# A change to a kernel

A Trainium2 kernel in raw Bass. Each change is traced through the code before it is run; then its result is given, and at the end why.

## The kernel

This version passes the check below. Parts that the changes do not touch are left out, as marked.

~~~python
from contextlib import ExitStack
import numpy as np
import concourse.bass as bass
from concourse import mybir
ALU = mybir.AluOpType
ACT = mybir.ActivationFunctionType
F32 = mybir.dt.float32
F32R = mybir.dt.float32r
BF16 = mybir.dt.bfloat16
I32 = mybir.dt.int32
I16 = mybir.dt.int16
X_AXIS = mybir.AxisListType.X
N = 1250
D = 512
TP = 125
NT = N // TP
KC = D // 128
# ... lines 18 to 22 left out
NB = -(-N // BW)
NPAD = NB * BW
MW = N // 3 + 1
HEADS = 8
E0 = 8
E1 = 16
FF = 256
LN_EPS = 1e-5
EPS = 1e-6
UNIT = 2048
AT_AR = 0
AT_W1 = NT * NPAD
AT_W0 = AT_W1 + 2 * UNIT
AT_W = [AT_W0, AT_W1]
# ... lines 37 to 45 stand in the diff
         + [f"f{e}" for e in range(E0)]
         + ["q1", "k1", "v1", "g1", "p1", "g1b", "sh"])
ROWS = ["bk", "bv", "bo", "mg1", "mbe1", "mb2", "mg2", "mbe2", "bp0", "bl0", "g0", "be0",
        "bp1", "bl1", "g1", "be1", "bp2", "bl2", "gnnA", "gnnB", "gnnb2", "bproj", "bs2"]
NROW = 5
COLS = {"bq": 0, "mb1": 4, "fb1": 6, "bs1": 6 + 2 * E0}
NCOL = 8 + 2 * E0
# ... lines 53 to 58 stand in the diff
        self.free = 0
        self.a = 0
        self.d = 0
        self.stage = 0
        self.seq = 0
        self.unit = 0
        self.rows = 0
        self.dma = 0
        self.pa = 0
        self.pd = 0
def program(nc, A, out):
    ctx = ExitStack()
    with ctx:
        def sb(name, shape, dt=F32):
# ... lines 73 to 80 stand in the diff
        d_wt = nc.dram_tensor("d_wt", [NT, TP, N], F32).ap()
        ps = ctx.enter_context(nc.psum_tensor("ps", [128, 8, 512], F32))
        home = -(-nc.sbuf_base // 32) * 32
        arena = sb("arena", [128, ARENA])
        def at(word, k):
            return arena[:, word:word + k]
        def f32r_at(name, word, shape):
            return nc.alloc_sbuf_tensor_at(name, shape, F32R, offset=home + 4 * word, align_bytes=16)
        AR = at(AT_AR, NT * NPAD)
        wraw = at(AT_RAW, UNIT)
        R1 = at(AT_R1, NT * D)
        R2 = at(AT_R2, NT * D)
        XH = f32r_at("XH", AT_XX, [128, KC, N])
# ... lines 94 to 100 stand in the diff
        wL = [w[:, 1, :] for w in slots]
        V = sb("V", [128, 4, 512])
        rows = sb("rows", [128, NROW, D])
        BC = sb("BC", [128, 2, N])
        cols = sb("cols", [128, NCOL])
        wg = V[:, 0, 256:256 + KC * 24]
# ... lines 107 to 116 stand in the diff
        A2 = AR[:, NT * D:2 * NT * D]
        A3 = AR[:, 2 * NT * D:]
        A1t = A1[0:TP, :].rearrange("p (t d) -> p t d", t=NT)
        A2t = A2[0:TP, :].rearrange("p (t d) -> p t d", t=NT)
        A1c = A1[:, 0:KC * N].rearrange("p (k n) -> p k n", k=KC)
        A2c = A2[:, 0:KC * N].rearrange("p (k n) -> p k n", k=KC)
        CT = AR[0:TP, :].rearrange("p (t d) -> p t d", t=NT)
        _at = [0]
        def sm(k, n=1):
            a = small[:, _at[0]:_at[0] + k * n]
            _at[0] += k * n
            return a
        bnst = sm(6 * NT)
        mv = sm(2 * NT)
        std = sm(NT)
        rstd = sm(NT)
        t10 = sm(NT)
        u10 = sm(NT)
        rsum = sm(NT)
        rinv = sm(NT)
        valid = sm(NT)
        kvb = BC[:, 0, 0:512].rearrange("p (c e) -> p c e", c=KC)
        blkA = sm(KC * HEADS)
        blkB = sm(KC * HEADS)
        ksc = sm(KC)
        qsc = sm(KC)
        acc12 = sm(12)
        acc12b = sm(12)
# ... lines 145 to 173 stand in the diff
            _bc[0] += k
            return a
        tri = bc(TP)[0:TP, :]
        k128 = bc(NT)
        t8 = bc(E * E).rearrange("p (e f) -> p e f", e=E)
        i17 = bc(NS)
        pcol = bc(1)
        ntile = bc(E1)
        stile = bc(E1)
        etile = bc(E1)
        cnt16 = bc(E1)
        nk = bc(E1 * NT).rearrange("p (g k) -> p g k", k=NT)
        pp = bc(E1 * E).rearrange("p (g e f) -> p g e f", g=2, e=E)
        cmpE = bc(2 * NS * E).rearrange("p (g i e) -> p g i e", g=2, i=NS)
        exf = bc(2 * NS)
        exi = bc(2 * NS).bitcast(I32)
# ... lines 190 to 195 stand in the diff
        stg = [R1[:, (3 * MW) * i:(3 * MW) * (i + 1)] for i in range(2)]
        wst = [R1[0:TP, 6 * MW + 1280 * i:6 * MW + 1280 * (i + 1)].rearrange("p (t e) -> p t e", t=NT) for i in range(2)]
        win = [R1[0:TP, NPAD * i:NPAD * (i + 1)] for i in range(2)]
        wout = [R2[0:TP, N * i:N * (i + 1)] for i in range(2)]
# ... lines 200 to 245 left out
        w_used = sem("w_used")
        rows_loaded = sem("rows_loaded")
        in_loaded = sem("in_loaded")
        act_dma = sem("act_dma")
        out_stored = sem("out_stored")
# ... lines 251 to 259 left out
        zeroed = sem("zeroed")
        head_done = sem("head_done")
        bank_loaded = [sem(f"bank_loaded{g}") for g in range(2)]
        route_consts = sem("route_consts")
        onehot_ready = sem("onehot_ready")
        slot_ready = sem("slot_ready")
        tile_experts = sem("tile_experts")
        mT_ready = sem("mT_ready")
        pa_full = sem("pa_full")
        pa_free = sem("pa_free")
# ... lines 270 to 275 stand in the diff
        h_full = sem("h_full")
        h_ready = sem("h_ready")
        ht_full = sem("ht_full")
# ... lines 279 to 287 stand in the diff
            return ps[:, j % 8, :]
        def end_stage(eng, n, k=3):
            n.stage += 1
            eng.drain().then_inc(stage_done, 1)
            eng.wait_ge(stage_done, 3 * n.stage)
        def row(name, w=D, o=0):
            return rows[0:TP, ROW_SLOT[name], o:o + w]
        def heads_dot(pe, n, qT, blk, eps):
            j = n.full
            pe.wait_ge(psum_free, j - 7)
            for t in range(NT):
                o = bank(j)[0:TP, 8 * t:8 * t + 8]
                for c in range(KC):
                    b = blk[:, 8 * c:8 * c + 8]
                    last = pe.matmul(o, lhsT=qT[:, c, TP * t:TP * t + TP], rhs=b, start=c == 0,
                                     stop=(eps is None and c == KC - 1), skip_group_check=True)
                if eps is not None:
                    for c in range(KC):
                        last = pe.matmul(o, lhsT=epsc.to_broadcast([128, TP]), rhs=blk[:, 8 * c:8 * c + 8], start=False,
                                         stop=c == KC - 1, skip_group_check=True)
# ... lines 308 to 318 left out
        def weighted_sums(pe, n, which):
            j = n.full
            pe.wait_ge(psum_free, j - 7)
            for c in range(KC):
                for t in range(NT):
                    last = pe.matmul(bank(j)[:, 8 * c:8 * c + 8], lhsT=R1t[:, t, 128 * c:128 * c + 128],
                                     rhs=s80[which][0:TP, 8 * t:8 * t + 8], start=t == 0, stop=t == NT - 1,
                                     skip_group_check=True)
# ... lines 327 to 342 left out
        def graph_pe(pe, n):
# ... lines 344 to 349 left out
            pe.transpose(ps[0:2 * NB, 2, 0:NPAIR], bnd_v[0:NPAIR, :], ident[0:NPAIR, 0:NPAIR]).then_inc(turn_full, 1)
            pe.wait_ge(bounds_ready, 3)
            pe.transpose(ps[0:1, 3, 0:2 * NB], bnd_c[0:2 * NB, 0:1], ident[0:2 * NB, 0:2 * NB]).then_inc(turn_full, 1)
# ... lines 353 to 386 left out
        def graph_dve(dve, n, seq):
            dve.wait_ge(act_dma, 16 * 5)
            dve.tensor_copy(srcf, V[0:TP, 0, 0:NCH].bitcast(I32)).then_inc(dve_seq, 1)
            dve.tensor_copy(dstf, V[0:TP, 1, 0:NCH].bitcast(I32)).then_inc(dve_seq, 1)
# ... lines 391 to 394 left out
            dve.sem_inc(oh_used, 2)
# ... lines 396 to 400 left out
            dve.tensor_reduce(mm2[0:NPAIR, 0:1], ps[0:NPAIR, 0, 0:TP], X_AXIS, ALU.min).then_inc(dve_seq, 1)
            dve.tensor_reduce(mm2[0:NPAIR, 1:2], ps[0:NPAIR, 1, 0:TP], X_AXIS, ALU.max).then_inc(dve_seq, 1)
# ... lines 403 to 410 left out
            dve.tensor_tensor(bnd_a, bnd_a, bnd_b, ALU.mult).then_inc(dve_seq, 1)
            n.seq += 1
            dve.wait_ge(dve_seq, n.seq)
            dve.tensor_scalar(bnd_v[0:NPAIR, 0:NB], bnd_a, iota_c[:, 0:1], None, ALU.mult).then_inc(dve_seq, 1)
            dve.tensor_scalar(bnd_v[0:NPAIR, NB:2 * NB], bnd_a, iota_c[:, 1:2], None, ALU.mult).then_inc(dve_seq, 1)
            n.seq += 2
            dve.wait_ge(dve_seq, n.seq)
            dve.sem_inc(bounds_ready, 1)
            dve.wait_ge(turn_full, 2)
            dve.tensor_reduce(bnd_c[0:2 * NB, 0:1], ps[0:2 * NB, 2, 0:NPAIR], X_AXIS, ALU.max).then_inc(bounds_ready, 1)
# ... lines 421 to 432 left out
            dve.tensor_tensor(bnd_f[0:1, 0:NB], bnd_f[0:1, 0:NB], ps[0:1, 3, 0:NB], ALU.max).then_inc(dve_seq, 1)
# ... lines 434 to 467 left out
            for b in range(NB):
                lo = dve.value_load(bnd_i[0:1, NB + b:NB + b + 1], min_val=0, max_val=NPAIR - 2)
                hi = dve.value_load(bnd_i[0:1, b:b + 1], min_val=2, max_val=NPAIR)
                with dve.Fori(lo, hi) as pair:
                    for i in range(2):
# ... lines 473 to 475 left out
                        dve.scalar_tensor_tensor(
# ... lines 477 to 480 left out
                            ALU.is_equal, ALU.mult).then_inc(oh_ready, 1)
# ... lines 482 to 485 left out
        def graph_act(act, n):
            act.dma_start(V[0:TP, 0, 0:NCH].bitcast(I32), A["src"]).then_inc(act_dma, 16)
            act.dma_start(V[0:TP, 1, 0:NCH].bitcast(I32), A["dst"]).then_inc(act_dma, 16)
            act.dma_start(ew, A["ew"]).then_inc(act_dma, 16)
            act.dma_start(cols[:, :], A["cols"]).then_inc(act_dma, 16)
            act.dma_start(wg[:, :], A["wg"]).then_inc(act_dma, 16)
            n.dma += 5
            act.wait_ge(act_dma, 16 * n.dma)
# ... lines 494 to 552 left out
        def transpose_w_dve(dve, n):
            for t in range(NT):
                dve.wait_ge(win_loaded[t % 2], 16 * (t // 2 + 1))
                dve.tensor_reduce(rsum[0:TP, t:t + 1], win[t % 2][:, 0:N], X_AXIS, ALU.add).then_inc(dve_out, 1)
            n.full += 3 * NT
            n.free += 3 * NT
            n.d += NT
        @block.sync
        def _(sp):
# ... lines 562 to 568 stand in the diff
                sp.dma_start(wraw, A["units"][u]).then_inc(w_loaded, 16)
            def load_bank(g, e):
                u = len(UNITS) + E * g + e
                sp.dma_start(wbank[g][:, UNIT * e:UNIT * e + 2 * UNIT].rearrange("p (e w) -> p e w", e=2),
# ... lines 573 to 600 stand in the diff
            def const(ins):
                nonlocal made
                ins.then_inc(consts_ready, 1)
                made += 1
# ... lines 605 to 611 stand in the diff
            const(pool.memset(lneps, LN_EPS))
            const(pool.affine_select(out=ident[:, :], in_=ident[:, :], compare_op=ALU.not_equal, fill=1.0,
                                     base=0, pattern=[[-1, 128]], channel_multiplier=1))
            for h in range(2):
                for c in range(KC):
                    const(pool.memset(mask_h[64 * h:64 * h + 64, c, 2 * c + h:2 * c + h + 1], 1.0))
                const(pool.memset(mask_p[64 * h:64 * h + 64, 64 * h:64 * h + 64], 1.0))
            const(pool.iota(iota8[:, :], [[-1, 8]], base=8, channel_multiplier=0,
                            allow_small_or_imprecise_dtypes=True))
            const(pool.iota(iota_s, [[1, 3 * MW]], base=0, channel_multiplier=0))
            const(pool.iota(iota_d, [[1, NPAD]], base=0, channel_multiplier=0, allow_small_or_imprecise_dtypes=True))
            const(pool.iota(iota_b, [[BW, NB]], base=0, channel_multiplier=0, allow_small_or_imprecise_dtypes=True))
            const(pool.iota(iota_c[:, 0:1], [[1, 1]], base=1, channel_multiplier=1,
                            allow_small_or_imprecise_dtypes=True))
            const(pool.iota(iota_c[:, 1:2], [[1, 1]], base=NPAIR, channel_multiplier=-1,
                            allow_small_or_imprecise_dtypes=True))
            assert made == CONSTS
            pool.wait_ge(dve_seq, 4)
            pool.partition_all_reduce(smw[0:TP, 1:2], smw[0:TP, 0:1], TP, bass.bass_isa.ReduceOp.max)\
                .then_inc(pool_max, 1)
            pool.wait_ge(pool_max, 1)
            pool.tensor_scalar(smw[0:TP, 2:3], smw[0:TP, 1:2], 0.0, -1.0, ALU.max, ALU.mult).then_inc(max_ready, 1)
            for u in range(len(UNITS)):
                pool.wait_ge(w_loaded, 16 * (u + 1))
                if u >= 2:
                    pool.wait_ge(w_used, u - 1)
                pool.tensor_copy(wH[u % 2], wraw).then_inc(pool_seq, 1)
                pool.wait_ge(pool_seq, u + 1)
                pool.tensor_tensor(wL[u % 2], wraw, wH[u % 2].bitcast(F32),
                                   ALU.subtract).then_inc(w_ready, 1)
            pool.wait_ge(head_done, 1)
            pool.memset(tri, 1.0).then_inc(route_consts, 1)
            pool.memset(t8, 1.0).then_inc(route_consts, 1)
            pool.wait_ge(route_consts, 2)
            pool.affine_select(out=tri, in_=tri, compare_op=ALU.is_gt, fill=0.0, base=0, pattern=[[1, TP]],
                               channel_multiplier=-1).then_inc(route_consts, 1)
            pool.affine_select(out=t8, in_=t8, compare_op=ALU.is_gt, fill=0.0, base=0, pattern=[[1, E], [-1, E]],
                               channel_multiplier=0).then_inc(route_consts, 1)
            pool.iota(k128, [[ST, NT]], base=0, channel_multiplier=0,
                      allow_small_or_imprecise_dtypes=True).then_inc(route_consts, 1)
            pool.iota(i17, [[1, NS]], base=0, channel_multiplier=0,
# ... lines 653 to 676 stand in the diff
            def job(mms):
                j = n.full
                if j >= 8:
                    pe.wait_ge(psum_free, j - 7)
                last = None
                for i, (o, l, r) in enumerate(mms):
                    last = pe.matmul(o, lhsT=l, rhs=r, start=(i == 0), stop=(i == len(mms) - 1),
                                     skip_group_check=True)
# ... lines 685 to 690 left out
            def unit_done():
                n.unit += 1
                pe.drain().then_inc(w_used, 1)
# ... lines 694 to 740 left out
            def x_to_cols(src):
                turn(src)
                end()
# ... lines 744 to 750 left out
            x_to_cols(lambda t: R1t[:, t, :])
# ... lines 752 to 754 left out
            for _ in range(2):
                H_, L_ = unit()
                gemm_rows(XH, XL, KC, v4(H_), v4(L_), D)
# ... lines 758 to 762 left out
            for c in range(KC):
                for t in range(NT):
                    pe.matmul(bank(j)[:, 128 * c:128 * c + 128], lhsT=A2t[:, t, 128 * c:128 * c + 128],
                              rhs=R2t[:, t, 128 * c:128 * c + 128], start=t == 0, stop=t == NT - 1,
                              skip_group_check=True)
# ... lines 768 to 774 stand in the diff
            end()
            heads_dot(pe, n, A1c, blkA, None)
            rows_attn(pe, n, A1c)
            end()
            x_to_cols(lambda t: A2t[:, t, :])
            H_, L_ = unit()
            gemm_rows(XH, XL, KC, v4(H_), v4(L_), D)
# ... lines 782 to 785 left out
            x_to_cols(lambda t: R2t[:, t, :])
# ... lines 787 to 791 left out
            gemm_rows(HH, HL, 2, H_[:, 1024:2048].rearrange("p (k n) -> p k n", k=2),
                      L_[:, 1024:2048].rearrange("p (k n) -> p k n", k=2), D, hidden_ready)
# ... lines 794 to 839 left out
            pe.matmul(bank(n.full)[:, :], lhsT=lgs2[0:E0, :], rhs=b2f[0:E0, :], start=True, stop=True,
                      skip_group_check=True).then_inc(psum_full, 1)
# ... lines 842 to 891 left out
            for c in range(KC):
                for t in range(NT):
                    last = pe.matmul(bank(j)[:, 128 * c:128 * c + 128], lhsT=R1t[:, t, 128 * c:128 * c + 128],
                                     rhs=A2t[:, t, 128 * c:128 * c + 128], start=t == 0, stop=t == NT - 1,
                                     skip_group_check=True)
# ... lines 897 to 934 left out
            gemm_rows(HH, HL, 1, H_[:, 1536:2048].rearrange("p (k n) -> p k n", k=1),
                      L_[:, 1536:2048].rearrange("p (k n) -> p k n", k=1), D)
            unit_done()
# ... lines 938 to 944 stand in the diff
                    pe.wait_ge(pa_free, j - 3)
                n.pa += 1
                return ps[:, j % 4, :]
            def dve_bank():
                j = n.pd
                if j >= 4:
                    pe.wait_ge(pd_free, j - 3)
                n.pd += 1
                return ps[:, 4 + j % 4, :]
            o = dve_bank()
            for t in range(NT):
# ... lines 956 to 960 left out
                for i, (l, r) in enumerate(mms):
                    last = pe.matmul(o[0:TP, E1 * t:E1 * t + E1], lhsT=l, rhs=r, start=i == 0,
                                     stop=i == len(mms) - 1, skip_group_check=True)
# ... lines 964 to 968 left out
            for (c0, w) in CH:
                for m in range(2):
                    o = act_bank()
                    f = slice(128 * m, 128 * m + 128)
                    for k in range(KC):
                        pe.matmul(o[:, 0:w], lhsT=H1[:, k, f], rhs=XH[:, k, c0:c0 + w], start=k == 0, stop=False,
                                  skip_group_check=True)
                        pe.matmul(o[:, 0:w], lhsT=L1[:, k, f], rhs=XH[:, k, c0:c0 + w], start=False, stop=False,
                                  skip_group_check=True)
# ... lines 978 to 984 stand in the diff
            for t in range(1, NT):
                last = pe.matmul(o[0:TP, E1 * t:160], lhsT=ones[0:TP, 0:TP], rhs=lg[0:TP, 0:160 - E1 * t],
                                 start=False, stop=t == NT - 1, skip_group_check=True)
            last.then_inc(pd_full, 1)
            o = dve_bank()
            pe.matmul(o[:, 0:E1], lhsT=ones[0:TP, :], rhs=cnt16[0:TP, :], start=True, stop=True,
                      skip_group_check=True).then_inc(pd_full, 1)
            for (c0, w) in CH:
                o = act_bank()
                for t in range(c0 // TP, (c0 + w) // TP):
                    last = pe.transpose(o[0:E1, TP * t - c0:TP * t - c0 + TP], pr[0:TP, E1 * t:E1 * t + E1],
                                        ident[0:TP, 0:TP])
                last.then_inc(pa_full, 1)
            for t in range(NT):
# ... lines 999 to 1001 left out
                for k in range(2):
                    pe.matmul(o[0:TP, :], lhsT=HH[:, k, s], rhs=H2[:, k, :], start=k == 0, stop=False,
                              skip_group_check=True)
                    pe.matmul(o[0:TP, :], lhsT=HH[:, k, s], rhs=L2[:, k, :], start=False, stop=False,
                              skip_group_check=True)
                    pe.matmul(o[0:TP, :], lhsT=HL[:, k, s], rhs=H2[:, k, :], start=False, stop=False,
                              skip_group_check=True)
                if t == 0:
                    pe.wait_ge(mT_ready, 3)
                pe.matmul(o[0:TP, :], lhsT=mT[:, s], rhs=b2e, start=False, stop=True,
                          skip_group_check=True).then_inc(pd_full, 1)
            unit_done()
            pe.wait_ge(pa_free, n.pa)
            def rows_to_cols(q):
                pe.wait_ge(row_loaded[q % 3], 16 * (q // 3 + 1))
                if q >= 2:
                    pe.wait_ge(xt_ready, q - 1)
                for k in range(KC):
                    last = pe.transpose(ps[:, q % 2, 128 * k:128 * k + 128], xrow[q % 3][:, 128 * k:128 * k + 128],
                                        ident[:, :])
                last.then_inc(xt_full, 1)
            def hidden(q, e):
                g = q // NS
                o = ps[:, 2 + q % 2, 0:FF]
# ... lines 1026 to 1036 stand in the diff
                if q >= 2:
                    pe.wait_ge(ht_ready, q - 1)
                for k in range(2):
                    last = pe.transpose(ps[:, 4 + q % 2, 128 * k:128 * k + 128], hs[q % 2][:, 128 * k:128 * k + 128],
                                        ident[:, :])
                last.then_inc(ht_full, 1)
            def expert_out(q, e):
                pe.wait_ge(ht_ready, q + 1)
                if q >= 2:
                    pe.wait_ge(y_ready, q - 1)
                for k in range(2):
                    last = pe.matmul(ps[:, 6 + q % 2, :], lhsT=hT[q % 2][:, k, :],
                                     rhs=wbank[q // NS][:, bass.ds(e + 1024 + D * k, D)], start=k == 0, stop=k == 1,
                                     skip_group_check=True)
                last.then_inc(y_full, 1)
            pe.wait_ge(tile_experts, 1)
            def expert_of(q):
                return pe.value_load(exi[0:1, q:q + 1], min_val=0, max_val=(E - 1) * UNIT)
# ... lines 1055 to 1057 left out
            pe.wait_ge(bank_loaded[0], 16 * (E // 2))
            hidden(0, here)
            pe.wait_ge(pd_free, n.pd)
            for q in range(2 * NS):
# ... lines 1062 to 1064 left out
                if q + 1 < 2 * NS:
                    if q + 1 == NS:
                        pe.wait_ge(bank_loaded[1], 16 * (E // 2))
# ... lines 1068 to 1072 left out
        def _(act):
            n = Counts()
            def end():
                if n.rows:
                    act.wait_ge(rows_loaded, 16 * n.rows)
# ... lines 1078 to 1104 left out
            def norm():
                act.wait_ge(dve_out, n.d + 1)
                act.activation(std[0:TP, :], mv[0:TP, :].rearrange("p (t two) -> p t two", two=2)[:, :, 1],
                               ACT.Sqrt, bias=lneps[0:TP, :]).then_inc(act_out, 1)
                n.d += 1
                n.a += 1
# ... lines 1111 to 1129 left out
            act.dma_start(R1t, A["x"].rearrange("(t p) d -> p t d", p=TP)).then_inc(in_loaded, 16)
            load_rows("bk", "bv", "bo", "mg1", "mbe1")
            end()
            act.wait_ge(zeroed, 32)
# ... lines 1134 to 1168 left out
            act.dma_start(A1t, A["x"].rearrange("(t p) d -> p t d", p=TP)).then_inc(in_loaded, 16)
# ... lines 1170 to 1172 left out
            act.dma_start(d_acc, R2t).then_inc(act_dma, 16)
            act.dma_start(AR[0:TP, :], d_cnt).then_inc(act_dma, 16)
            n.dma += 2
            act.wait_ge(act_dma, 16 * n.dma)
# ... lines 1177 to 1180 left out
            for l in range(3):
                for t in range(NT):
                    act.wait_ge(psum_free, n.free + t + 1)
                    act.activation(R2t[:, t, :], R2t[:, t, :], ACT.Relu).then_inc(act_out, 1)
# ... lines 1185 to 1198 left out
                if l == 2:
                    act.dma_start(R2t, d_acc).then_inc(act_dma, 16)
# ... lines 1201 to 1213 left out
            act.dma_start(b2f[0:E0, :], A["b2f"]).then_inc(act_dma, 16)
# ... lines 1215 to 1217 left out
            act.activation(pr[0:TP, 0:80], lg[0:TP, 0:80], ACT.Exp).then_inc(act_out, 1)
            act.wait_ge(act_dma, 16 * n.dma)
# ... lines 1220 to 1310 left out
            norm()
# ... lines 1312 to 1315 left out
            load_rows("bs2")
            end()
            norm()
            end()
# ... lines 1320 to 1327 stand in the diff
            for (c0, w) in CH:
                for m in range(2):
                    if i == 1:
                        act.wait_ge(dve_out, n.d + 1)
                        act.activation(pr[0:TP, :], lg[0:TP, :], ACT.Exp).then_inc(act_out, 1)
# ... lines 1333 to 1335 left out
                    act.activation(V[:, i % 4, 0:w], ps[:, i % 4, 0:w], ACT.Gelu,
                                   bias=cols[:, base + m:base + m + 1]).then_inc(pa_free, 1)
# ... lines 1338 to 1340 left out
            for i, (c0, w) in enumerate(CH):
                act.wait_ge(pa_full, 6 + i + 1)
                act.activation(mT[:, c0:c0 + w], ps[0:E1, (6 + i) % 4, 0:w], ACT.Copy).then_inc(pa_free, 1)
            act.wait_ge(pa_free, 9)
            act.sem_inc(mT_ready, 3)
# ... lines 1346 to 1351 left out
            def gelu(q):
# ... lines 1353 to 1355 left out
                act.activation(hs[q % 2], ps[:, 2 + q % 2, 0:FF], ACT.Gelu).then_inc(h_ready, 1)
# ... lines 1357 to 1365 left out
        def _(dve):
# ... lines 1367 to 1369 left out
            def own(ins):
                ins.then_inc(dve_seq, 1)
                n.seq += 1
# ... lines 1373 to 1388 left out
            def norm(src, dst, w=D, g=None, b=None):
                for t in range(NT):
                    own(dve.bn_stats(bnst[0:TP, 6 * t:6 * t + 6], src[:, t, :]))
                settle()
                for t in range(NT):
                    ins = dve.bn_aggr(mv[0:TP, 2 * t:2 * t + 2], bnst[0:TP, 6 * t:6 * t + 6])
                    if t < NT - 1:
                        own(ins)
                    else:
                        ins.then_inc(dve_out, 1)
                m2 = mv[0:TP, :].rearrange("p (t two) -> p t two", two=2)
                dve.wait_ge(dve_out, n.d + 1)
                settle()
                own(dve.tensor_scalar(u10[0:TP, :], m2[:, :, 1], LN_EPS, None, ALU.add))
                dve.wait_ge(act_out, n.a + 1)
                own(dve.reciprocal(rstd[0:TP, :], std[0:TP, :]))
                settle()
                own(dve.tensor_tensor(t10[0:TP, :], rstd[0:TP, :], rstd[0:TP, :], ALU.mult))
                settle()
                own(dve.tensor_tensor(t10[0:TP, :], t10[0:TP, :], u10[0:TP, :], ALU.mult))
                settle()
                own(dve.tensor_scalar(t10[0:TP, :], t10[0:TP, :], -0.5, 1.5, ALU.mult, ALU.add))
                settle()
                own(dve.tensor_tensor(rstd[0:TP, :], rstd[0:TP, :], t10[0:TP, :], ALU.mult))
                settle()
                for t in range(NT):
                    own(dve.tensor_scalar(dst[:, t, :], src[:, t, :], m2[:, t, 0:1], rstd[0:TP, t:t + 1],
                                          ALU.subtract, ALU.mult))
                if g is not None:
                    settle()
                    own(dve.tensor_tensor(dst, dst, g.unsqueeze(1).to_broadcast([TP, NT, w]), ALU.mult))
                    settle()
                    own(dve.tensor_tensor(dst, dst, b.unsqueeze(1).to_broadcast([TP, NT, w]), ALU.add))
                settle()
                n.d += 1
                n.a += 1
# ... lines 1425 to 1494 left out
            dve.tensor_tensor(c8(blkA), mask_h[:, :, :],
                              bank(j + 1)[:, 0:8].rearrange("p (c two) -> p c two", two=2)[:, :, 0:1]
                              .to_broadcast([128, KC, HEADS]), ALU.mult).then_inc(psum_free, 1)
# ... lines 1498 to 1513 left out
            for t in range(NT):
                dve.wait_ge(psum_full, n.full + t + 1)
                dve.tensor_tensor(R2t[:, t, :], bank(n.full + t)[0:TP, :], row("bo"), ALU.add).then_inc(psum_free, 1)
# ... lines 1517 to 1550 left out
            dve.tensor_tensor(R2t, R2t, A1t, ALU.add).then_inc(dve_out, 1)
# ... lines 1552 to 1593 left out
            dve.wait_ge(act_dma, 16 * 8)
# ... lines 1595 to 1693 left out
            for (i, blk) in ((0, blkB), (1, blkA)):
                dve.wait_ge(psum_full, n.full + 1)
                dve.scalar_tensor_tensor(c8(blk), bank(n.full)[:, 0:32].rearrange("p (c h) -> p c h", c=KC), EPS,
                                         mask_h[:, :, :], ALU.add, ALU.mult).then_inc(psum_free, 1)
# ... lines 1698 to 1705 left out
            dve.sem_inc(psum_free, 1)
# ... lines 1707 to 1719 left out
            dve.sem_inc(psum_free, 1)
# ... lines 1721 to 1736 left out
            dve.tensor_tensor(kvb, bank(n.full).rearrange("p (c e) -> p c e", c=KC),
                              mask_p[:, :].unsqueeze(1).to_broadcast([128, KC, 128]), ALU.mult).then_inc(psum_free, 1)
# ... lines 1739 to 1780 left out
            norm(hg, hg, 128, row("gnnA", 128, 384), row("gnnB", 128))
# ... lines 1782 to 1786 left out
            for t in range(NT):
# ... lines 1788 to 1791 left out
                own(dve.tensor_scalar(v, v, 0.0, valid[0:TP, t:t + 1], ALU.max, ALU.mult))
                settle()
                own(dve.tensor_tensor(R2t[:, t, :], R2t[:, t, :], v, ALU.add))
            settle()
# ... lines 1796 to 1802 stand in the diff
            own(dve.tensor_tensor(R2t, R2t, row("bs2").unsqueeze(1).to_broadcast([TP, NT, D]), ALU.add))
            dve.wait_ge(pd_full, 1)
            dve.tensor_tensor(lg[0:TP, :].rearrange("p (t e) -> p t e", e=E1),
                              ps[0:TP, 4, 0:160].rearrange("p (t e) -> p t e", e=E1),
                              row("gnnB", E1, 128).unsqueeze(1).to_broadcast([TP, NT, E1]), ALU.add).then_inc(pd_free, 1)
            dve.wait_ge(pd_free, 1)
            a0 = n.a
            G = 2 * NT
            l3 = lg[0:TP, :].rearrange("p (g e) -> p g e", e=E)
            p3 = pr[0:TP, :].rearrange("p (g e) -> p g e", e=E)
            g1 = gate[0:TP, :].unsqueeze(2).to_broadcast([TP, G, E])
            i8 = iota8[0:TP, :].unsqueeze(1).to_broadcast([TP, G, E])
            own(dve.tensor_reduce(gate[0:TP, :], l3, X_AXIS, ALU.max))
# ... lines 1816 to 1818 left out
            own(dve.tensor_reduce(gate[0:TP, :], p3, X_AXIS, ALU.add))
            settle()
            own(dve.reciprocal(gate[0:TP, :], gate[0:TP, :]))
            settle()
            own(dve.tensor_tensor(p3, p3, g1, ALU.mult))
            settle()
            own(dve.tensor_reduce(gate[0:TP, :], p3, X_AXIS, ALU.max))
# ... lines 1826 to 1828 left out
            own(dve.tensor_tensor(l3, l3, i8, ALU.mult))
            settle()
            own(dve.tensor_reduce(mtop[0:TP, 0:G], l3, X_AXIS, ALU.max))
            settle()
# ... lines 1833 to 1841 stand in the diff
                dve.tensor_tensor(HL[:, i % 2, c0:c0 + w], V[:, i % 4, 0:w], HH[:, i % 2, c0:c0 + w].bitcast(F32),
                                  ALU.subtract).then_inc(dve_out, 1)
            for i in range(6):
# ... lines 1845 to 1851 stand in the diff
            own(dve.tensor_reduce(ntile, nk, X_AXIS, ALU.add))
            settle()
            own(dve.tensor_tensor(pp, t8.unsqueeze(1).to_broadcast([128, 2, E, E]),
                                  ntile.rearrange("p (g f) -> p g f", g=2).unsqueeze(2).to_broadcast([128, 2, E, E]),
                                  ALU.mult))
# ... lines 1857 to 1859 left out
            w3 = wk[0:TP, :].rearrange("p (t g) -> p t g", t=NT)
            dve.scalar_tensor_tensor(w3, stile[0:TP, :].unsqueeze(1).to_broadcast([TP, NT, E1]), float(ST),
                                     ps[0:TP, 5, 0:160].rearrange("p (t g) -> p t g", t=NT), ALU.mult, ALU.add)\
                .then_inc(pd_free, 2)
            own(dve.tensor_tensor(etile, stile, ntile, ALU.add))
            dve.wait_ge(pd_free, 3)
            own(dve.tensor_tensor(wk[0:TP, :], wk[0:TP, :], lg[0:TP, :], ALU.mult))
            settle()
            own(dve.tensor_reduce(slotf[0:TP, :], wk[0:TP, :].rearrange("p (g e) -> p g e", e=E), X_AXIS, ALU.add))
            settle()
            dve.tensor_copy(sloti[0:TP, :], slotf[0:TP, :]).then_inc(slot_ready, 1)
            own(dve.tensor_tensor(cmpE, etile.rearrange("p (g e) -> p g e", g=2).unsqueeze(2).to_broadcast([128, 2, NS, E]),
                                  i17.unsqueeze(1).unsqueeze(3).to_broadcast([128, 2, NS, E]), ALU.is_le))
# ... lines 1873 to 1875 left out
            own(dve.tensor_scalar(exf, exf, float(E - 1), None, ALU.min))
            settle()
            own(dve.tensor_scalar(ohx[0:E, :], exf[0:E, :], pcol[0:E, :], None, ALU.is_equal))
            own(dve.tensor_scalar(exi[0:1, :], exf[0:1, :], float(UNIT), None, ALU.mult))
            settle()
            dve.sem_inc(tile_experts, 1)
# ... lines 1882 to 1905 stand in the diff
def lay_out(i):
    def chunks(w):
        k, m = w.shape
        return w.reshape(k // 128, 128, m).transpose(1, 0, 2).reshape(128, -1)
    def pair(w1, w2):
        return np.concatenate([chunks(w1), chunks(w2)], axis=1)
    g = np.concatenate([chunks(i["L1_gnn_Wm"]), chunks(i["L1_gnn_W1"]), chunks(i["L1_gnn_W2"])], axis=1)
# ... lines 1913 to 1917 left out
    units += [chunks(qkv[:, D * k:D * k + D]) for k in range(3)]
    units += [g, chunks(i["L1_mix_W_proj"].T), g, pair(i["L1_ffn_Ws1"], i["L1_ffn_Ws2"])]
    for b in ("sp", "fq"):
# ... lines 1921 to 1923 left out
    gnn_b = np.concatenate([i["L1_gnn_beta"], i["L1_ffn_br_sp"], i["L1_ffn_br_fq"], np.zeros(368, f)])
    rows = {"bk": "L0_mix_bk", "bv": "L0_mix_bv", "bo": "L0_mix_bo", "mg1": "L0_mix_g1", "mbe1": "L0_mix_be1",
            "mb2": "L0_mix_b2", "mg2": "L0_mix_g2", "mbe2": "L0_mix_be2", "gnnb2": "L1_gnn_b2",
            "bproj": "L1_mix_b_proj", "bs2": "L1_ffn_bs2"}
    for l in range(3):
        rows[f"bp{l}"], rows[f"bl{l}"] = f"L0_gnn_bp{l}", f"L0_gnn_bl{l}"
    for l in range(2):
        rows[f"g{l}"], rows[f"be{l}"] = f"L0_gnn_g{l}", f"L0_gnn_be{l}"
    row_list = [gnn_a if r == "gnnA" else gnn_b if r == "gnnB" else i[rows[r]] for r in ROWS]
    cols = [i["L0_mix_bq"], i["L0_mix_b1"], i["L0_ffn_b1"], i["L1_ffn_bs1"]]
    return {
# ... lines 1935 to 1939 left out
        "rows": np.stack(row_list),
        "cols": np.ascontiguousarray(np.concatenate([c.reshape(-1, 128) for c in cols]).T),
        "wg": chunks(np.concatenate([i["L0_ffn_Wg"], i["L1_ffn_Wr_sp"], i["L1_ffn_Wr_fq"]], axis=1)),
        "b2f": i["L0_ffn_b2"],
        "b1e": np.concatenate([i["L1_ffn_b1_sp"], i["L1_ffn_b1_fq"]], axis=1),
        "b2e": np.concatenate([i["L1_ffn_b2_sp"], i["L1_ffn_b2_fq"]]),
    }
# ... lines 1947 to 1953 stand in the diff
        args[name] = nc.dram_tensor(f"in_{name}", a.shape, mybir.dt.from_np(a.dtype), kind="ExternalInput").ap()
    out = nc.dram_tensor("out_0", (N, D), F32, kind="ExternalOutput").ap()
    program(nc, args, out)
    r = _run(nc, [arrays], core_ids=[0])
    return r.results[0]["out_0"]
~~~

## The check

Each version is built for the chip and then run in the instruction-level simulator with its race detector on. The run must end, and the outputs must be finite and agree with the reference within bounds. A version can fail by a data race, a semaphore race, a deadlock, NaN or inf, wrong values, a read of memory that it has not written, or a refusal by the build. The simulator fills memory that was never written with NaN and refuses most reads of bytes that still belong to an earlier tile.

## Change 1, to the kernel above

~~~diff
--- before.py
+++ after.py
@@ -37,9 +37,9 @@
 AT_RAW = AT_W0 + 2 * UNIT
 AT_XX = AT_RAW + UNIT
 AT_R1 = AT_XX + 2 * KC * N + 4 * N
-AT_R2 = AT_R1 + NT * D
+XW = D + 4
+AT_R2 = AT_R1 + NT * XW
 AT_BANK = [AT_AR, AT_XX]
-AT_YT = AT_R1 + 1536
 ARENA = AT_R2 + NT * D
 UNITS = (["mq", "mk", "mv", "mo", "mf"]
          + [f"{w}{l}" for l in range(3) for w in ("wp", "wr", "wl")]
@@ -53,6 +53,8 @@
 E = 8
 ST = 128
 NS = (N - E) // ST + E
+HEAD = 3
+SMALL = 776
 class Counts:
     def __init__(self):
         self.full = 0
@@ -73,8 +75,7 @@
             return ctx.enter_context(nc.sbuf_tensor(name, shape, dt))
         def sem(name):
             return ctx.enter_context(nc.semaphore(name))
-        d_xs = [nc.dram_tensor(f"d_xs{g}", [NS * ST, D], F32).ap() for g in range(2)]
-        d_ys = [nc.dram_tensor(f"d_ys{g}", [NS * ST, D], F32).ap() for g in range(2)]
+        d_xs = [nc.dram_tensor(f"d_xs{g}", [NS * ST, XW], F32).ap() for g in range(2)]
         d_acc = nc.dram_tensor("d_acc", [TP, NT, D], F32).ap()
         d_cnt = nc.dram_tensor("d_cnt", [TP, NT * NPAD], F32).ap()
         d_w = nc.dram_tensor("d_w", [NT, TP, NPAD], F32).ap()
@@ -94,7 +95,7 @@
         XL = f32r_at("XL", AT_XX + KC * N, [128, KC, N])
         HH = f32r_at("HH", AT_XX + 2 * KC * N, [128, 2, N])
         HL = f32r_at("HL", AT_XX + 2 * KC * N + 2 * N, [128, 2, N])
-        zeros = at(AT_XX, D)
+        zeros = at(AT_XX, XW)
         wbank = [at(AT_BANK[g], E * UNIT) for g in range(2)]
         slots = [f32r_at(f"wslot{i}", AT_W[i], [128, 2, UNIT]) for i in range(2)]
         wH = [w[:, 0, :] for w in slots]
@@ -107,10 +108,11 @@
         wgH = sb("wgH", [128, KC, 24], F32R)
         wgL = sb("wgL", [128, KC, 24], F32R)
         ident = sb("ident", [128, 128])
-        ones = sb("ones", [128, 128])
+        ones2 = sb("ones", [128, 2])
+        ones = ones2[:, 0:1].to_broadcast([128, 128])
         mask_h = sb("mask_h", [128, KC, HEADS])
         mask_p = sb("mask_p", [128, 128])
-        small = sb("small", [128, 936])
+        small = sb("small", [128, SMALL])
         R1t = R1[0:TP, :].rearrange("p (t d) -> p t d", t=NT)
         R2t = R2[0:TP, :].rearrange("p (t d) -> p t d", t=NT)
         A1 = AR[:, 0:NT * D]
@@ -145,29 +147,29 @@
         LG0 = _at[0]
         s80 = [sm(80) for _ in range(5)]
         lg = small[:, LG0:LG0 + 160]
-        wk = small[:, LG0 + 160:LG0 + 320]
-        pr = sm(160)
+        pr = small[:, LG0 + 160:LG0 + 320]
         wtop = sm(2 * NT)
         mtop = sm(80)
         gate = sm(20)
         epsc = sm(1)
         lneps = sm(1)
         mT = BC[0:E1, 1, :]
-        assert _at[0] <= 936, _at[0]
+        assert _at[0] <= SMALL, _at[0]
         iota8 = sb("iota8", [128, 8])
         lgs2 = V[:, 2, 0:128]
         b2f = V[:, 3, :]
         MfA = A3[0:TP, :].rearrange("p (t d) -> p t d", t=NT)
         MfB = R1[0:TP, 0:NT * 256].rearrange("p (t d) -> p t d", t=NT)
         hg = A2[0:TP, 0:NT * 128].rearrange("p (t d) -> p t d", t=NT)
-        xrow = [rows[:, i, :] for i in (1, 3, 4)]
+        flat = rows[:, :, :].rearrange("p s d -> p (s d)")
+        xrow = [flat[:, D + XW * i:D + XW * i + XW] for i in range(3)]
+        XNt = at(AT_R1, NT * XW)[0:TP, :].rearrange("p (t d) -> p t d", t=NT)
         xsT = [V[:, i, :].rearrange("p (k e) -> p k e", k=KC) for i in range(2)]
         hs = [wraw[:, FF * i:FF * i + FF] for i in range(2)]
         hT = [wraw[:, 2 * FF + FF * i:3 * FF + FF * i].rearrange("p (k e) -> p k e", k=2) for i in range(2)]
-        ysb = [wraw[:, 4 * FF + D * i:4 * FF + D * i + D] for i in range(2)]
-        yt = [at(AT_YT + D * i, D)[0:TP, :] for i in range(4)]
-        b1e = rows[0:E, 0, :]
-        b2e = rows[0:E1, 2, :]
+        ysb = [wraw[:, 4 * FF:4 * FF + D], wraw[:, 4 * FF + D:4 * FF + 2 * D], V[:, 3, :]]
+        b1e = V[0:E, 2, :]
+        b2e = rows[0:E1, 0, :]
         _bc = [0]
         def bc(k):
             a = BC[:, 0, _bc[0]:_bc[0] + k]
@@ -190,6 +192,10 @@
         ohx = bc(2 * NS)
         slotf = bc(2 * NT)
         sloti = bc(2 * NT).bitcast(I32)
+        wk = bc(160)
+        backi = bc(6).bitcast(I32)
+        mgate = bc(6)
+        itok = bc(NT)
         assert _bc[0] <= N
         def slab_of(i):
             return (A1 if i == 0 else A2)[0:TP, 0:NT * 500].rearrange("p (t e) -> p t e", t=NT)
@@ -270,6 +276,7 @@
         pd_full = sem("pd_full")
         pd_free = sem("pd_free")
         scattered = [sem(f"scattered{g}") for g in range(2)]
+        scattered_head = sem("scattered_head")
         row_loaded = [sem(f"row_loaded{i}") for i in range(3)]
         xt_full = sem("xt_full")
         xt_ready = sem("xt_ready")
@@ -279,9 +286,11 @@
         ht_ready = sem("ht_ready")
         y_full = sem("y_full")
         y_ready = sem("y_ready")
-        y_stored = [sem(f"y_stored{i}") for i in range(2)]
-        gathered = [sem(f"gathered{i}") for i in range(4)]
-        added = sem("added")
+        b1_loaded = sem("b1_loaded")
+        back_ready = sem("back_ready")
+        meta_ready = sem("meta_ready")
+        y_added = [sem(f"y_added{i}") for i in range(3)]
+        base_ready = sem("base_ready")
         block = ctx.enter_context(nc.Block())
         CONSTS = 7 + 1 + 2 * (KC + 1) + 1 + 5
         def bank(j):
@@ -562,7 +571,7 @@
             sp.wait_ge(consts_ready, 1)
             for g in range(2):
                 sp.dma_start(d_xs[g].rearrange("(i p) d -> p i d", p=ST),
-                             zeros.unsqueeze(1).to_broadcast([ST, NS, D])).then_inc(zeroed, 16)
+                             zeros.unsqueeze(1).to_broadcast([ST, NS, XW])).then_inc(zeroed, 16)
             for u in range(len(UNITS)):
                 if u >= 1:
                     sp.wait_ge(w_ready, u)
@@ -573,28 +582,29 @@
                              A["units"][u:u + 2].rearrange("e p w -> p e w")).then_inc(bank_loaded[g], 16)
             def load_row(q):
                 g, i = q // NS, q % NS
-                sp.wait_ge(scattered[g], 16 * NT)
+                if g == 0:
+                    sp.wait_ge(scattered[0], 16 * NT)
+                else:
+                    sp.wait_ge(scattered[1], 16 * (NT - HEAD))
                 if q >= 3:
                     sp.wait_ge(xt_full, q - 2)
+                    sp.wait_ge(back_ready, 2 * (q - 2))
                 sp.dma_start(xrow[q % 3], d_xs[g][ST * i:ST * i + ST, :]).then_inc(row_loaded[q % 3], 16)
             sp.wait_ge(head_done, 1)
             for e in range(0, E, 2):
                 load_bank(0, e)
+            sp.wait_ge(w_used, len(UNITS))
+            sp.dma_start(b1e, A["b1e"]).then_inc(b1_loaded, 16)
             for q in range(3):
                 load_row(q)
-            for q in range(2 * NS):
-                if q + 3 < 2 * NS:
-                    load_row(q + 3)
-                if q in (2, 4, 6, 8):
-                    sp.wait_ge(w_used, len(UNITS))
-                    sp.wait_ge(scattered[1], 16 * NT)
-                    load_bank(1, q - 2)
-                sp.wait_ge(y_ready, q + 1)
-                sp.dma_start(d_ys[q // NS][ST * (q % NS):ST * (q % NS) + ST, :], ysb[q % 2]).then_inc(y_stored[q % 2], 16)
             for t in range(NT):
-                sp.wait_ge(added, NT + t + 1)
+                sp.wait_ge(base_ready, t + 1)
                 sp.dma_start(out[TP * t:TP * t + TP, :], R2t[:, t, :]).then_inc(out_stored, 16)
-            sp.wait_ge(out_stored, 16 * NT)
+            for q in range(2 * NS - 3):
+                if q in (1, 3, 5, 7):
+                    sp.wait_ge(scattered_head, 16 * HEAD)
+                    load_bank(1, q - 1)
+                load_row(q + 3)
         @block.gpsimd
         def _(pool):
             made = 0
@@ -605,7 +615,7 @@
                 pool.wait_ge(consts_ready, made)
             const(pool.memset(zeros, 0.0))
             const(pool.memset(ident[:, :], 0.0))
-            const(pool.memset(ones[:, :], 1.0))
+            const(pool.memset(ones2[:, :], 1.0))
             const(pool.memset(mask_h[:, :, :], 0.0))
             const(pool.memset(mask_p[:, :], 0.0))
             const(pool.memset(epsc, EPS))
@@ -653,24 +663,29 @@
                       allow_small_or_imprecise_dtypes=True).then_inc(route_consts, 1)
             pool.iota(pcol, [[1, 1]], base=0, channel_multiplier=1,
                       allow_small_or_imprecise_dtypes=True).then_inc(route_consts, 1)
+            pool.iota(itok, [[-TP, NT]], base=N, channel_multiplier=-1,
+                      allow_small_or_imprecise_dtypes=True).then_inc(route_consts, 1)
             pool.wait_ge(zeroed, 32)
             pool.wait_ge(slot_ready, 1)
+            pool.wait_ge(meta_ready, 1)
             for g in range(2):
                 for t in range(NT):
+                    done = scattered_head if g == 1 and t < HEAD else scattered[g]
                     pool.indirect_dma_start(
                         out=d_xs[g], out_offset=bass.IndirectOffsetOnAxis(ap=sloti[0:TP, 2 * t + g:2 * t + g + 1], axis=0),
-                        in_=R1t[:, t, :], in_offset=None, compute_op=ALU.add).then_inc(scattered[g], 16)
-            for g in range(2):
-                for i in range(2):
-                    pool.wait_ge(y_stored[i], 16 * ((NS * (g + 1) + 1 - i) // 2))
-                for t in range(NT):
-                    m = NT * g + t
-                    if m >= 4:
-                        pool.wait_ge(added, m - 3)
-                    pool.indirect_dma_start(
-                        out=yt[m % 4], out_offset=None, in_=d_ys[g],
-                        in_offset=bass.IndirectOffsetOnAxis(ap=sloti[0:TP, 2 * t + g:2 * t + g + 1], axis=0))\
-                        .then_inc(gathered[m % 4], 16)
+                        in_=XNt[:, t, :], in_offset=None).then_inc(done, 16)
+            pool.wait_ge(out_stored, 16 * NT)
+            for q in range(2 * NS):
+                if q == NS:
+                    for i in range(3):
+                        pool.wait_ge(y_added[i], 16 * len(range(i, NS, 3)))
+                pool.wait_ge(y_ready, q + 1)
+                pool.indirect_dma_start(
+                    out=out, out_offset=bass.IndirectOffsetOnAxis(ap=backi[:, q % 3:q % 3 + 1], axis=0),
+                    in_=ysb[q % 3], in_offset=None, bounds_check=N - 1, oob_is_err=False, compute_op=ALU.add)\
+                    .then_inc(y_added[q % 3], 16)
+            for i in range(3):
+                pool.wait_ge(y_added[i], 16 * len(range(i, 2 * NS, 3)))
         @block.tensor
         def _(pe):
             n = Counts()
@@ -768,7 +783,7 @@
             for c in range(KC):
                 for t in range(NT):
                     last = pe.matmul(bank(j + 1)[:, 2 * c:2 * c + 2], lhsT=A2t[:, t, 128 * c:128 * c + 128],
-                                     rhs=ones[0:TP, 0:2], start=t == 0, stop=t == NT - 1,
+                                     rhs=ones2[0:TP, :], start=t == 0, stop=t == NT - 1,
                                      skip_group_check=True)
             last.then_inc(psum_full, 1)
             n.full += 1
@@ -938,7 +953,7 @@
             end()
             normed()
             end()
-            x_to_cols(lambda t: R1t[:, t, :])
+            x_to_cols(lambda t: XNt[:, t, 0:D])
             def act_bank():
                 j = n.pa
                 if j >= 4:
@@ -978,7 +993,7 @@
                         last = pe.matmul(o[:, 0:w], lhsT=H1[:, k, f], rhs=XL[:, k, c0:c0 + w], start=False,
                                          stop=k == KC - 1, skip_group_check=True)
                     last.then_inc(pa_full, 1)
-            pe.wait_ge(route_consts, 7)
+            pe.wait_ge(route_consts, 8)
             pe.wait_ge(onehot_ready, 1)
             o = dve_bank()
             last = pe.matmul(o[0:TP, 0:160], lhsT=tri, rhs=lg[0:TP, :], start=True, stop=False, skip_group_check=True)
@@ -1026,11 +1041,13 @@
                 pe.wait_ge(xt_ready, q + 1)
                 if q >= 2:
                     pe.wait_ge(h_ready, q - 1)
-                pe.matmul(o, lhsT=ohx[0:E, q:q + 1].to_broadcast([E, ST]), rhs=b1e[:, FF * g:FF * g + FF],
-                          start=True, stop=False, skip_group_check=True)
                 for k in range(KC):
-                    last = pe.matmul(o, lhsT=xsT[q % 2][:, k, :], rhs=wbank[g][:, bass.ds(e + FF * k, FF)],
-                                     start=False, stop=k == KC - 1, skip_group_check=True)
+                    pe.matmul(o, lhsT=xsT[q % 2][:, k, :], rhs=wbank[g][:, bass.ds(e + FF * k, FF)],
+                              start=k == 0, stop=False, skip_group_check=True)
+                if q == 0:
+                    pe.wait_ge(b1_loaded, 16)
+                last = pe.matmul(o, lhsT=ohx[0:E, q:q + 1].to_broadcast([E, ST]), rhs=b1e[:, FF * g:FF * g + FF],
+                                 start=False, stop=True, skip_group_check=True)
                 last.then_inc(h_full, 1)
             def hidden_to_cols(q):
                 pe.wait_ge(h_ready, q + 1)
@@ -1320,8 +1337,7 @@
             split_cols()
             end()
             act.dma_start(b2e, A["b2e"]).then_inc(act_dma, 16)
-            act.dma_start(b1e, A["b1e"]).then_inc(act_dma, 16)
-            n.dma += 2
+            n.dma += 1
             act.wait_ge(act_dma, 16 * n.dma)
             base = COLS["bs1"]
             i = 0
@@ -1796,7 +1812,7 @@
             skip(NT)
             end()
             dve.sem_inc(head_done, 1)
-            norm(R2t, R1t)
+            norm(R2t, XNt[:, :, 0:D])
             end()
             split_cols()
             end()
@@ -1833,9 +1849,12 @@
             own(dve.tensor_tensor(l3, i8, mtop[0:TP, 0:G].unsqueeze(2).to_broadcast([TP, G, E]), ALU.is_equal))
             settle()
             own(dve.tensor_tensor(p3, l3, g1, ALU.mult))
+            own(dve.tensor_copy(XNt[:, :, D + 1:D + 3], gate[0:TP, :].rearrange("p (t g) -> p t g", g=2)))
             own(dve.tensor_reduce(cnt16[0:TP, :], lg[0:TP, :].rearrange("p (t g) -> p g t", t=NT), X_AXIS, ALU.add))
             settle()
             dve.sem_inc(onehot_ready, 1)
+            dve.wait_ge(route_consts, 8)
+            dve.tensor_copy(XNt[:, :, D], itok[0:TP, :]).then_inc(meta_ready, 1)
             def split_hidden(i):
                 c0, w = CH[i // 2]
                 dve.wait_ge(act_out, a0 + 2 + max(i, 0) if i else a0 + 1)
@@ -1845,7 +1864,7 @@
                 split_hidden(i)
             nps = ps[:, 6, 0:E1]
             dve.wait_ge(pd_full, 3)
-            dve.wait_ge(route_consts, 7)
+            dve.wait_ge(route_consts, 8)
             own(dve.tensor_tensor(nk, nps.unsqueeze(2).to_broadcast([128, E1, NT]),
                                   k128.unsqueeze(1).to_broadcast([128, E1, NT]), ALU.is_gt))
             settle()
@@ -1882,24 +1901,31 @@
             for t in range(NT):
                 dve.wait_ge(pd_full, 3 + t + 1)
                 dve.tensor_tensor(R2t[:, t, :], ps[0:TP, 4 + (3 + t) % 4, :], R2t[:, t, :], ALU.add).then_inc(pd_free, 1)
-            def add_routed(m):
-                g, t = m // NT, m % NT
-                dve.wait_ge(gathered[m % 4], 16 * (m // 4 + 1))
-                dve.scalar_tensor_tensor(R2t[:, t, :], yt[m % 4], gate[0:TP, 2 * t + g:2 * t + g + 1], R2t[:, t, :],
-                                         ALU.mult, ALU.add).then_inc(added, 1)
+                dve.wait_ge(pd_free, 3 + t + 1)
+                dve.sem_inc(base_ready, 1)
+            def read_meta(q):
+                g = q // NS
+                dve.wait_ge(row_loaded[q % 3], 16 * (q // 3 + 1))
+                if q >= 6:
+                    dve.wait_ge(y_added[q % 3], 16 * (q // 3 - 1))
+                dve.tensor_scalar(backi[:, q % 6:q % 6 + 1], xrow[q % 3][:, D:D + 1], -1.0, float(N), ALU.mult, ALU.add)\
+                    .then_inc(back_ready, 1)
+                dve.tensor_copy(mgate[:, q % 6:q % 6 + 1], xrow[q % 3][:, D + 1 + g:D + 2 + g]).then_inc(back_ready, 1)
+            read_meta(0)
+            read_meta(1)
             for q in range(2 * NS):
                 dve.wait_ge(ht_full, q + 1)
                 if q >= 2:
                     dve.wait_ge(y_full, q - 1)
                 dve.tensor_copy(hT[q % 2], ps[:, 4 + q % 2, 0:FF].rearrange("p (k e) -> p k e", k=2)).then_inc(ht_ready, 1)
+                if q + 2 < 2 * NS:
+                    read_meta(q + 2)
+                if q >= 3:
+                    dve.wait_ge(y_added[q % 3], 16 * (q // 3))
+                dve.wait_ge(back_ready, 2 * q + 2)
                 dve.wait_ge(y_full, q + 1)
-                if q >= 2:
-                    dve.wait_ge(y_stored[q % 2], 16 * (q // 2))
-                dve.tensor_copy(ysb[q % 2], ps[:, 6 + q % 2, :]).then_inc(y_ready, 1)
-                if q >= 2 * NS - NT:
-                    add_routed(q - (2 * NS - NT))
-            for t in range(NT):
-                add_routed(NT + t)
+                dve.tensor_scalar(ysb[q % 3], ps[:, 6 + q % 2, :], mgate[:, q % 6:q % 6 + 1], None, ALU.mult)\
+                    .then_inc(y_ready, 1)
 ROW_SLOT = {"bk": 0, "bv": 1, "bo": 2, "mg1": 3, "mbe1": 4, "mb2": 0, "mg2": 1, "mbe2": 2, "bp0": 3, "bl0": 4,
             "g0": 0, "be0": 1, "bp1": 2, "bl1": 3, "g1": 0, "be1": 1, "bp2": 4, "bl2": 2,
             "gnnA": 0, "gnnB": 1, "gnnb2": 3, "bproj": 2, "bs2": 4}
@@ -1947,7 +1973,7 @@
 def kernel(**inputs):
     import concourse.bacc as _bacc
     from concourse.bass_utils import run_bass_kernel_spmd as _run
-    nc = _bacc.Bacc("TRN2", target_bir_lowering=False, num_devices=1, dynamic_dma_scratch_size=1024)
+    nc = _bacc.Bacc("TRN2", target_bir_lowering=False, num_devices=1, dynamic_dma_scratch_size=2048)
     arrays, args = {}, {}
     for name, a in lay_out({k: np.asarray(v) for k, v in inputs.items()}).items():
         arrays[f"in_{name}"] = a
~~~

### Trace

1. The hunks, in the diff's order.
   - Constants: XW=516, R1 grows by 40 words, AT_YT is gone, HEAD=3, SMALL=776.
   - DRAM: `d_xs` rows become 516 wide, `d_ys` is gone.
   - `zeros` is 516 wide. `ones` becomes a broadcast of `ones2`. `pr` moves into s80 space and `wk` into BC.
   - `xrow` takes 516-word slices of `rows`, `ysb` has three buffers (the third is V[:,3]), `b1e` sits in V[:,2], `b2e` in rows slot 0. New `backi`, `mgate`, `itok`.
   - Semaphores: scattered_head, b1_loaded, back_ready, meta_ready, y_added[3], base_ready.
   - SP: new load order and base stores. Pool: plain scatters, then adds into `out`.
   - PE: `ones2`, XNt source, route_consts 8, bias matmul last.
   - ACT: one DMA fewer. DVE: meta columns, `read_meta`, scaled `ysb`. DMA scratch goes 1024 to 2048.

2. Space. Arena +160 B, `ones` -504 B, `small` -640 B, scratch +1024 B (if counted per partition): +40 B. NPAD is printed as `NB * BW`, but BW is not. Taking 1280, the arena is about 193,280 B, V 8192, rows 10240, BC 10000, and the small tensors about 5,200 B. With 2048 B of scratch this is about 228,900 B of the 229,376 B that the Trainium skill's SBUF page gives per partition. Alignment adds tens of bytes, so it fits under that assumption.
   `small`: 246 words to LG0, +400, +122 = 768, under 776. BC: 983 up to `sloti`, +160+6+6+10 = 1165, under 1250.

3. Does bank 1 overwrite XNt before the scatters read it? Bank 1 is 16384 words from AT_XX, and that region holds 15000, so 1384 words enter R1: 1384/516 = 2.7, tiles 0 to 2. `load_bank(1, q - 1)` waits `scattered_head` 48 (g=1 tiles 0..2). Group 0 was already awaited by `load_row(0)` (160). XH and HH are covered by `w_used, len(UNITS)`. Closed.

4. Rows and V. xrow covers words 512..2060. It overlaps gnnB and bs2, both read by DVE before slot_ready, which precedes the scatter that load_row awaits. `b1e` goes into V[:,2] after w_used of the last unit, so after `split_hidden` fed PE. `b2e` in slot 0 follows the gnnA norm through ACT's several `end()` calls. The ACT count drops by one together with its DMA. PE waits `b1_loaded` before the moved bias matmul, and start is on k==0, stop on the bias. Closed.

5. Meta columns. The pool increments route_consts: two memsets, two selects, k128, i17, pcol, itok = 8, matching the waits. The pool reaches itok after head_done and its unit loop, neither of which needs DVE's later work, so DVE's earlier wait is no cycle. itok = 1250-125t-p, and `backi` = 1250 minus that = the token. A pad row holds 0 and gives 1250, beyond `bounds_check=N - 1`, so it is skipped.
   Column D+3 gets no write. In tiles 0..8 that word lies in old R1 bytes, but in tile 9 it is word 5159, past old R1's 5120, and no printed line writes it. The scatter copies it and nothing computes with column 515. A copy of an unwritten word is a risk of G; how strictly the simulator treats an uncomputed copy does not appear in the code.

6. Adds into `out`. `pool.wait_ge(out_stored, 16 * NT)` orders the base stores. Within one g a token belongs to one slot, and at q=17 the pool waits 16*6, 16*6, 16*5, all 17 adds. That heeds the skill's DMA page, which says an accumulate beside another access of the same bytes loses writes. `ysb[q % 3]` reuse waits `y_added[q % 3], 16 * (q // 3)`: q=3 waits 16 (q=0 done), q=33 waits 176. Only one add per semaphore is in flight. Closed.

7. The index ring. DVE writes `backi[:, q % 6:q % 6 + 1]` and `mgate[:, q % 6...]`, and scales with `mgate[:, q % 6...]`. The pool reads `backi[:, q % 3:q % 3 + 1]`. Do these name one column?
   - q=0,1,2: write 0,1,2 and read 0,1,2. They agree.
   - q=3: write column 3, read column 0. q=4 writes 4, reads 1; q=5 writes 5, reads 2.
   - q=6,7,8 agree again; q=9 writes 3, reads 0.
   - q=33: write column 3, read column 0.
   So tile 3's products are added at tile 0's tokens (or tile 6's). Columns 3..5 are never read. Finite wrong sums result on many rows.

8. Is the read of column 0 at q=3 ordered with the write for q=6? DVE's guard is `dve.wait_ge(y_added[q % 3], 16 * (q // 3 - 1))`: q=6 waits 16, meaning the add of q=0 completed. `read_meta(6)` runs in iteration q=4, after ht_full 5, y_full 3 and the hT copy. The pool issues q=3's add after y_ready 4, given at the end of iteration 3. After that point DVE's write needs row_loaded[0] >= 48, and SP issues that load on xt_full 4 and back_ready 8, neither waiting on the pool's q=3. Iteration 4's own y_added wait comes after `read_meta(6)` and names y_added[1]. Nothing therefore puts the q=3 read before the write of column 0. The guard is sized for a six-column reader, and under it a reader of q%3 is open.

9. It repeats: q=4 against `read_meta(7)` (waits y_added[1] >= 16, only q=1), q=5 against 8, and q=9 against 12, whose guard of 48 covers q=0, 3, 6 but not 9. The unordered pair exists on every schedule.

10. Remaining rings. `mgate` and its readers are both on DVE, with `back_ready, 2 * q + 2` before use. `load_row(q)` waits xt_full q-2 and back_ready 2(q-2), so xrow reuse covers both readers. The two-bank PSUM reuse at 4 + q%2 and 6 + q%2 keeps its waits: PE waits y_ready for banks 6 and 7.

11. Weighing. The index mismatch gives an unordered read and write of `backi` during the run, first at q=3 against q=6, and wrong sums at the end. The race detector should meet the race before any output comparison. The unwritten word in tile 9 is a lesser possibility, earlier in time but of uncertain treatment. The forecast is a data race on `backi`, with wrong values as the next candidate.

Verdict before the run: it fails with a data race (chance of passing: 3 in 100).

### Result

The version read memory that it had not written, or went out of bounds.

~~~text
RuntimeError: Attempt to read data for sbuf tensor arena (id: 6) accessed memory that's partially uninitialized
~~~

## Trying a fix

Step 5 found it: the scatters copy all 516 words of `XNt`, and tile 9's column D+3, `arena` word 5159 past AT_R1, has no writer. The repair here is to write that column before `meta_ready`. Steps 7 to 9 name a hidden second fault, `backi` read by `q % 3`.

~~~diff
--- before.py
+++ after.py
@@ -682,5 +682,5 @@
                 pool.wait_ge(y_ready, q + 1)
                 pool.indirect_dma_start(
-                    out=out, out_offset=bass.IndirectOffsetOnAxis(ap=backi[:, q % 3:q % 3 + 1], axis=0),
+                    out=out, out_offset=bass.IndirectOffsetOnAxis(ap=backi[:, q % 6:q % 6 + 1], axis=0),
                     in_=ysb[q % 3], in_offset=None, bounds_check=N - 1, oob_is_err=False, compute_op=ALU.add)\
                     .then_inc(y_added[q % 3], 16)
@@ -1851,4 +1851,5 @@
             own(dve.tensor_tensor(p3, l3, g1, ALU.mult))
             own(dve.tensor_copy(XNt[:, :, D + 1:D + 3], gate[0:TP, :].rearrange("p (t g) -> p t g", g=2)))
+            own(dve.tensor_copy(XNt[:, :, D + 3], gate[0:TP, 0:NT]))
             own(dve.tensor_reduce(cnt16[0:TP, :], lg[0:TP, :].rearrange("p (t g) -> p g t", t=NT), X_AXIS, ALU.add))
             settle()
~~~

Column D+3 gets finite filler, and `settle()` orders it before `meta_ready`, so the scatter reads only written words; `own` keeps the count. With `q % 6`, the pool reads the column DVE wrote, and the guard `16 * (q // 3 - 1)` covers its last reader: q=9 waits 32, the add of q=3. No space changes. The remaining risk is a further fault behind the early stop, in the adds into `out` or the moved `wk` and `pr`. Chance of passing: 82 in 100.

The patched version passed the check.

The run confirms that the patched version passes the check; it was not run on a chip. The new copy gives column D+3 a writer before `meta_ready`, so the patch cures the unwritten read, at the price of one more DVE copy. That copy changes no output, because no printed line uses column 515: for this word it only satisfies the check, and of the two hunks only `q % 6` changes what a chip would compute. The `q % 6` hunk makes the read of `backi` match its write, but no run tested it alone, and its race was never seen in a run.

## Why change 1 failed

The check names a read of unwritten memory among the ways to fail, as its statement says, and makes no exception for a DMA source whose word is never used in a computation. Before the change each scattered row was `R1t[:, t, :]`, 512 words, all filled by `norm(R2t, R1t)`. For a chip the code settles harmlessness: column 515 reaches `xrow`, where columns up to `D + 2` alone are used.

The trace in hindsight. Step 5 found the unwritten word and then left it open: "how strictly the simulator treats an uncomputed copy does not appear in the code". The stated check already answers it.

Step 11 then ranked it as "a lesser possibility, earlier in time". It lies on every schedule, and the g = 0 scatters precede every row load, hence every `y_ready` and every add, so it had to come first.

Steps 7 to 9 describe a real second fault by the code. The patched version does not have it. The failing run stopped before the adds, so the race and the wrong sums were not seen in a run. Those sums would harm a chip as well: the q = 3 products would go to the tokens of another slot tile.

To carry over. When a row is widened for extra columns and then copied whole by a DMA, list the writer of every column. Check separately every row that the wider stride carries past the end of the old, already filled buffer.
